# Repacking of the softmax-max rows in the score operands, with the matching mask rows of K, and the output stages split into halves

A Trainium2 kernel in raw Bass, reviewed for correctness before it was run.

## The reference

~~~python
import numpy as np
import jax
import jax.numpy as jnp
def _softmax(x, axis=-1):
    return jax.nn.softmax(x, axis=axis)
def _gelu(x):
    return jax.nn.gelu(x, approximate=True)
def _silu(x):
    return jax.nn.silu(x)
def _sigmoid(x):
    return jax.nn.sigmoid(x)
def _layernorm(x, axis=-1, eps=1e-05):
    m = jnp.mean(x, axis=axis, keepdims=True)
    v = jnp.var(x, axis=axis, keepdims=True)
    return (x - m) / jnp.sqrt(v + eps)
def _scatter_add(tgt, idx, src, axis=0):
    return tgt.at[idx].add(src)
def _segment_sum(src, seg, n):
    return jax.ops.segment_sum(src, seg, n)
kernel_name = 'mk_seq_preln_d1_jaxref_r8_666251'
def setup_inputs(seed: int=0):
    np.random.seed(seed)
    _w = jnp.asarray
    def _L0_attn_setup():
        import jax, jax.numpy as jnp
        import numpy as np
        B, S, E = (4, 256, 128)
        H, KVH = (16, 4)
        D = E // H
        QL, KVL = (64, 32)
        ROPE_BASE = 10000.0
        def _rope(x):
            d = x.shape[-1]
            inv_freq = 1.0 / ROPE_BASE ** (jnp.arange(0, d, 2, dtype=jnp.float32) / d)
            t = jnp.arange(x.shape[1], dtype=jnp.float32)
            freqs = jnp.outer(t, inv_freq)
            cos = jnp.cos(freqs)[None, :, None, :].astype(x.dtype)
            sin = jnp.sin(freqs)[None, :, None, :].astype(x.dtype)
            x1, x2 = (x[..., ::2], x[..., 1::2])
            r1 = x1 * cos - x2 * sin
            r2 = x1 * sin + x2 * cos
            return jnp.stack([r1, r2], axis=-1).reshape(x.shape)
        key = jax.random.key(seed)
        ks = jax.random.split(key, 7)
        s = 0.02
        return {'x': jax.random.normal(ks[0], (B, S, E), dtype=jnp.float32), 'Wqa': jax.random.normal(ks[1], (E, QL), dtype=jnp.float32) * s, 'Wqb': jax.random.normal(ks[2], (QL, E), dtype=jnp.float32) * s, 'Wkva': jax.random.normal(ks[3], (E, KVL), dtype=jnp.float32) * s, 'Wkvb': jax.random.normal(ks[4], (KVL, KVH * D * 2), dtype=jnp.float32) * s, 'Wout': jax.random.normal(ks[5], (E, E), dtype=jnp.float32) * s, 'bout': jax.random.normal(ks[6], (E,), dtype=jnp.float32) * s}
    _L0_attn_in = _L0_attn_setup()
    def _L0_ffn_setup():
        import jax, jax.numpy as jnp
        import numpy as np
        B, S, D_MODEL, D_FF, E, R, TOP_K = (4, 256, 128, 512, 8, 16, 2)
        key = jax.random.key(seed)
        ks = jax.random.split(key, 9)
        sd = 1.0 / np.sqrt(D_MODEL)
        return {'hidden_states': jax.random.normal(ks[0], (B, S, D_MODEL), jnp.float32), 'wi': jax.random.normal(ks[1], (D_FF, D_MODEL), jnp.float32) * sd, 'bi': jax.random.normal(ks[2], (D_FF,), jnp.float32) * 0.01, 'wo': jax.random.normal(ks[3], (D_MODEL, D_FF), jnp.float32) * (1.0 / np.sqrt(D_FF)), 'bo': jax.random.normal(ks[4], (D_MODEL,), jnp.float32) * 0.01, 'lora_A': jax.random.normal(ks[5], (E, R, D_MODEL), jnp.float32) * sd, 'lora_B': jax.random.normal(ks[6], (E, D_FF, R), jnp.float32) * 0.02, 'gate_w': jax.random.normal(ks[7], (E, D_MODEL), jnp.float32) * sd, 'gate_b': jax.random.normal(ks[8], (E,), jnp.float32) * 0.01}
    _L0_ffn_in = _L0_ffn_setup()
    _d = {'L0_attn_x': _L0_attn_in['x'], 'L0_attn_Wqa': _L0_attn_in['Wqa'], 'L0_attn_Wqb': _L0_attn_in['Wqb'], 'L0_attn_Wkva': _L0_attn_in['Wkva'], 'L0_attn_Wkvb': _L0_attn_in['Wkvb'], 'L0_attn_Wout': _L0_attn_in['Wout'], 'L0_attn_bout': _L0_attn_in['bout'], 'L0_ffn_wi': _L0_ffn_in['wi'], 'L0_ffn_bi': _L0_ffn_in['bi'], 'L0_ffn_wo': _L0_ffn_in['wo'], 'L0_ffn_bo': _L0_ffn_in['bo'], 'L0_ffn_lora_A': _L0_ffn_in['lora_A'], 'L0_ffn_lora_B': _L0_ffn_in['lora_B'], 'L0_ffn_gate_w': _L0_ffn_in['gate_w'], 'L0_ffn_gate_b': _L0_ffn_in['gate_b']}
    _x0 = _d['L0_attn_x']
    _d['L0_attn_x'] = jax.random.normal(jax.random.fold_in(jax.random.key(seed), 1), (4, 512, 128), dtype=_x0.dtype)
    del _x0
    return _d
def reference(L0_attn_x, L0_attn_Wqa, L0_attn_Wqb, L0_attn_Wkva, L0_attn_Wkvb, L0_attn_Wout, L0_attn_bout, L0_ffn_wi, L0_ffn_bi, L0_ffn_wo, L0_ffn_bo, L0_ffn_lora_A, L0_ffn_lora_B, L0_ffn_gate_w, L0_ffn_gate_b):
    def _L0_attn_ref(x, Wqa, Wqb, Wkva, Wkvb, Wout, bout):
        import jax, jax.numpy as jnp
        import numpy as np
        B, S, E = (4, 256, 128)
        H, KVH = (16, 4)
        D = E // H
        QL, KVL = (64, 32)
        ROPE_BASE = 10000.0
        def _rope(x):
            d = x.shape[-1]
            inv_freq = 1.0 / ROPE_BASE ** (jnp.arange(0, d, 2, dtype=jnp.float32) / d)
            t = jnp.arange(x.shape[1], dtype=jnp.float32)
            freqs = jnp.outer(t, inv_freq)
            cos = jnp.cos(freqs)[None, :, None, :].astype(x.dtype)
            sin = jnp.sin(freqs)[None, :, None, :].astype(x.dtype)
            x1, x2 = (x[..., ::2], x[..., 1::2])
            r1 = x1 * cos - x2 * sin
            r2 = x1 * sin + x2 * cos
            return jnp.stack([r1, r2], axis=-1).reshape(x.shape)
        b, s, _ = x.shape
        scale = D ** (-0.5)
        q = (x @ Wqa @ Wqb).reshape(b, s, H, D)
        kv = (x @ Wkva @ Wkvb).reshape(b, s, KVH, D, 2)
        k, v = (kv[..., 0], kv[..., 1])
        q = _rope(q)
        k = _rope(k)
        g = H // KVH
        k = jnp.repeat(k, g, axis=2)
        v = jnp.repeat(v, g, axis=2)
        scores = jnp.einsum('bqhd,bkhd->bhqk', q, k) * scale
        causal = jnp.triu(jnp.ones((s, s), dtype=bool), k=1)
        scores = jnp.where(causal[None, None], -jnp.inf, scores)
        w = jax.nn.softmax(scores, axis=-1)
        out = jnp.einsum('bhqk,bkhd->bqhd', w, v).reshape(b, s, E)
        return out @ Wout + bout
    def _L0_ffn_ref(hidden_states, wi, bi, wo, bo, lora_A, lora_B, gate_w, gate_b):
        import jax, jax.numpy as jnp
        import numpy as np
        B, S, D_MODEL, D_FF, E, R, TOP_K = (4, 256, 128, 512, 8, 16, 2)
        logits = jnp.einsum('bsd,ed->bse', hidden_states, gate_w) + gate_b
        scores = jax.nn.softmax(logits, axis=-1)
        top_v, top_i = jax.lax.top_k(scores, TOP_K)
        val_sum = top_v.sum(axis=-1)
        out = jnp.zeros_like(hidden_states)
        for e in range(E):
            count = (top_i == e).sum(axis=-1).astype(hidden_states.dtype)
            gate = count * val_sum
            inter = jnp.einsum('bsd,fd->bsf', hidden_states, wi) + bi + jnp.einsum('bsr,fr->bsf', jnp.einsum('bsd,rd->bsr', hidden_states, lora_A[e]), lora_B[e])
            h = jax.nn.relu(inter)
            expert_out = jnp.einsum('bsf,df->bsd', h, wo) + bo
            out = out + gate[..., None] * expert_out
        return out
    x = L0_attn_x
    x = x + _L0_attn_ref(_layernorm(x, axis=-1), L0_attn_Wqa, L0_attn_Wqb, L0_attn_Wkva, L0_attn_Wkvb, L0_attn_Wout, L0_attn_bout)
    x = x + _L0_ffn_ref(_layernorm(x, axis=-1), L0_ffn_wi, L0_ffn_bi, L0_ffn_wo, L0_ffn_bo, L0_ffn_lora_A, L0_ffn_lora_B, L0_ffn_gate_w, L0_ffn_gate_b)
    return x
_drawn_inputs = setup_inputs
def setup_inputs(seed=0):
    import zlib
    import numpy as np
    out = dict(_drawn_inputs(seed))
    spreads = {}
    factors = {'L0_attn_Wqa': 8.0,
     'L0_attn_Wqb': 8.0,
     'L0_attn_Wkva': 8.0,
     'L0_attn_Wkvb': 8.0,
     'L0_attn_Wout': 8.0,
     'L0_ffn_bi': 8.0,
     'L0_ffn_bo': 6.452,
     'L0_ffn_gate_b': 29.636,
     'L0_attn_bout': 5.313}
    for name, (base, spread) in spreads.items():
        noise = np.random.default_rng([zlib.crc32(name.encode()), seed]).standard_normal(out[name].shape)
        drawn = base * np.exp(spread * noise) if base else spread * noise
        out[name] = jnp.asarray(drawn.astype(out[name].dtype))
    for name, factor in factors.items():
        out[name] = (out[name] * factor).astype(out[name].dtype)
    return out
~~~

## The kernel before

This version passed the check below.

Parts that the change does not touch are left out, as marked.

~~~python
from contextlib import ExitStack
import concourse.bass as bass
from concourse import mybir
ALU = mybir.AluOpType
ACT = mybir.ActivationFunctionType
AX = mybir.AxisListType
F32 = mybir.dt.float32
BF16 = mybir.dt.bfloat16
P = 128
LN_EPS = 1e-5
MASKED = -1e30
SLOTS = 8
MAX_ROW = 48
NPOS = 11
MAX_UNITS = 11
EXP_UNITS = 10
MAX_LEAD = 6
BASE_AT = [(1, 9), (1, 8), (2, 9), (2, 10)]
FIRST_AT = [(2, 4), (2, 5), (2, 9), (2, 10)]
RELU_AT = [(2, 5), (2, 6), (2, 10), (3, 0)]
SECOND_AT = [(2, 6), (2, 7), (3, 0), (3, 1)]
HIDDEN_AT = [(2, 7), (2, 8), (3, 1), (3, 2)]
DOWN_AT = [(3, 3), (3, 4), (3, 5), (3, 6)]
SETUP_IDENT = 3
SETUP = 9
def max_at(n, g, p):
    if p < MAX_UNITS - MAX_LEAD:
        return n + 1, (g + 1) % 4, p + MAX_LEAD
    return n + 2, (g + 2) % 4, p - (MAX_UNITS - MAX_LEAD)
def max_place(k):
    if k == 0:
        return 0, 0, 4, P
    if k < 3:
        return 1, 2 * (k - 1), 2, 2 * P
    if k < 7:
        return 2, k - 3, 1, 3 * P
    return 3, k - 7, 1, 4 * P
# ... lines 38 to 43 left out
def bass_preln_attention_moe_lora(nc: bass.Bass, x, w_q, w_kv, w_big, rows, tables, y):
    B, _, T, E = x.shape
    S = T * P
    D = 8
    H = E // D
    G = 4
    HG = H // G
    HK = H + G
    QL = w_q.shape[0]
    KVL = w_kv.shape[0]
    NE = 8
    R = P // NE
    FC = 4
    QKV = (HK + G) * D
    SCALE = float(D) ** -0.5
    assert S == 512 and E == P and HG == 4 and T == 4
    with ExitStack() as ctx:
        def sb(name, shape, dt=F32):
            return ctx.enter_context(nc.sbuf_tensor(name, shape, dt))
        def sem(name):
            return ctx.enter_context(nc.semaphore(name))
# ... lines 65 to 97 left out
        rq = sb("rq", [P, T * H, D])
        rk = sb("rk", [P, T * G, D])
        rest_q = sb("rest_q", [P, T * H, D])
        rest_k = sb("rest_k", [P, T * G, D])
        q_parts = sb("q_parts", [P, T * H, SLOTS * D], BF16)
        k_parts = sb("k_parts", [P, T * G, 2, SLOTS * D], BF16)
        q_t = sb("q_t", [P, G, 2, S], BF16)
        k_t = sb("k_t", [P, G, 2, S], BF16)
        v_aug = sb("v_aug", [P, T, G, 32])
        neg_max = sb("neg_max", [P, T, HG])
        max_rest = sb("max_rest", [P, T, HG])
        max_parts = sb("max_parts", [P, T, HG, 3], BF16)
        max_t = sb("max_t", [6, 2, S], BF16)
        probs = sb("probs", [P, 2, EXP_UNITS, S])
        o_sb = sb("o_sb", [P, S])
        rcp = sb("rcp", [P, T, HG])
        att = sb("att", [P, T, H, D])
        x_res = sb("x_res", [P, T, E])
        x_bias = sb("x_bias", [P, T, E])
        att_t = sb("att_t", [P, S])
        x1 = sb("x1", [P, T, E])
        st2 = sb("st2", [P, T, 6])
        mv2 = sb("mv2", [P, T, 2])
        ve2 = sb("ve2", [P, T])
        rstd2 = sb("rstd2", [P, T])
# ... lines 123 to 146 left out
        max_ps = ctx.enter_context(nc.psum_tensor("max_ps", [P, 2, S], F32))
        sc_ps = ctx.enter_context(nc.psum_tensor("sc_ps", [P, 2, S], F32))
        pv_ps = ctx.enter_context(nc.psum_tensor("pv_ps", [P, S], F32))
        a_ps = ctx.enter_context(nc.psum_tensor("a_ps", [P, S], F32))
        f_ps = ctx.enter_context(nc.psum_tensor("f_ps", [P, 2, S], F32))
# ... lines 152 to 229 left out
        HEAD_START = [(stats2, 1), (hid_done, FC), (y_done, 1), (y_out, 16)]
        block = ctx.enter_context(nc.Block())
        def a_jobs(first, last):
            jobs = []
            for g in range(G):
# ... lines 235 to 245 left out
        LAST_STORES = [(0, T - 1), (T - 1, T)]
        LAST_JOBS = [("out_t", 0), ("u1_t", 0), ("ud_t", 0)]
# ... lines 248 to 269 left out
        F_PREP = [["xn1_t", "qkv0", "qkv1"], []]
        F_FFN = [["xn2_t", "router0", "c0", "c0+", "c2", "c2+"],
# ... lines 272 to 328 left out
        def _(sp):
            sp.dma_start(x_sb[:, :, :], x[0]).then_inc(x_in, 16)
            sp.dma_start(wq_in[:, :], w_q).then_inc(small_in, 16)
            sp.dma_start(wkv_in[:, :], w_kv).then_inc(small_in, 16)
            sp.dma_start(tab_sb[:, :], tables).then_inc(tab_in, 16)
            sp.dma_start(wbig[:, :], w_big).then_inc(big_in, 16)
            sp.dma_start(row_sb[:, :], rows.to_broadcast([P, 2 * E + NE])).then_inc(big_in, 16)
            def load_x(b):
                wait_from(sp, xn1_done, b)
                sp.dma_start(x_sb[:, :, :], x[b]).then_inc(x_in, 16)
            def load_residual(b):
                wait_from(sp, bias_added, b)
                sp.dma_start(x_res[:, :, :], x[b]).then_inc(xres_in, 16)
            def max_rows(n, g):
                sp.wait_ge(maxt_done, n + 1)
                for c in range(2):
                    r = 64 * c + MAX_ROW
                    sp.dma_start(q_t[r:r + 3, g, :, :], max_t[3 * c:3 * c + 3, :, :]).then_inc(max_rows_in, 16)
            def store(b):
                sp.wait_ge(y_done, b + 2)
                sp.dma_start(y[b], y_sb[:, :, :]).then_inc(y_out, 16)
            def step(b, first=False, last=False, load=True):
                for g in range(G):
                    if g == 1:
                        load_residual(b)
                        if load:
                            load_x(b + 2)
                    if not (last and g == 3):
                        max_rows(4 * b + g + 1, (g + 1) % G)
                    if g == 3 and not first:
                        store(b - 1)
            load_x(1)
            max_rows(0, 0)
            step(0, first=True)
            with sp.Fori(1, B - 2) as b:
                step(b)
            step(B - 2, load=False)
            step(B - 1, last=True, load=False)
            for t0, t1 in LAST_STORES:
                sp.wait_ge(last_y, t1)
                sp.dma_start(y[B - 1][:, t0:t1, :], y_sb[:, t0:t1, :]).then_inc(y_out, 16)
            sp.wait_ge(y_out, 16 * (B + len(LAST_STORES)))
        @block.gpsimd
        def _(pool):
            n_setup = 0
            for semaphore, count in HEAD_START:
                pool.sem_inc(semaphore, count)
            def done(ins):
                nonlocal n_setup
                ins.then_inc(setup, 1)
                n_setup += 1
            done(nc.gpsimd.memset(ident_f[:, :], 0.0))
            done(nc.gpsimd.memset(neg_half[:, :], -0.5))
            pool.wait_ge(setup, 2)
            done(nc.gpsimd.affine_select(out=ident_f[:, :], in_=ident_f[:, :], compare_op=ALU.not_equal, fill=1.0,
                                         base=0, pattern=[[-1, P]], channel_multiplier=1))
            assert n_setup == SETUP_IDENT
            def setup_others():
                for m in (ident_b, mask_b):
                    done(nc.gpsimd.memset(m[:], 0.0))
                pool.wait_ge(setup, SETUP_IDENT + 2)
                done(nc.gpsimd.affine_select(out=ident_b[:, :], in_=ident_b[:, :], compare_op=ALU.not_equal, fill=1.0,
                                             base=0, pattern=[[-1, P]], channel_multiplier=1))
                done(nc.gpsimd.affine_select(out=mask_b[:, :, :], in_=mask_b[:, :, :], compare_op=ALU.is_ge, fill=MASKED,
                                             base=0, pattern=[[0, HG], [-1, P]], channel_multiplier=1))
                done(nc.gpsimd.memset(v_aug[:, :, :, D + 1:32], 0.0))
                done(nc.gpsimd.memset(v_aug[:, :, :, D:D + 1], 1.0))
                assert n_setup == SETUP
            def rstd(stats, n, var, ve, out, chain, k, ready):
                wait_apart(pool, stats, n)
                nc.gpsimd.tensor_scalar(ve[:, :], var[:, :, 1], LN_EPS, None, ALU.add).then_inc(chain, 1)
                pool.wait_ge(chain, k)
                nc.gpsimd.tensor_tensor(out[:, :], ve[:, :], neg_half[:, :], ALU.pow).then_inc(ready, 1)
            def rstd1_of(b):
                rstd(stats1, b + 1, mv1, ve1, rstd1, c_pool, 2 * b if not isinstance(b, int) or b else 1, rstd1_done)
            def rotate_products(b, k0, k1):
                pool.wait_ge(raw_done, 2 * b + 2)
                for out, in0, in1 in rotation(0, T)[k0:k1]:
                    last = nc.gpsimd.tensor_tensor(out, in0, in1, ALU.mult)
                if k1 == 3:
                    last.then_inc(c_pool, 1)
            def rotate_sums(b):
                pool.wait_ge(c_pool, 2 * b + 1)
                pool.wait_ge(parts_done, 2 * b)
                for out, in0, in1 in rotation_sums(0, T):
                    last = nc.gpsimd.tensor_tensor(out, in0, in1, ALU.add)
                last.then_inc(rope_done, 1)
            def split_rests(b):
                pool.wait_ge(high_done, 2 * b + 1)
                nc.gpsimd.tensor_tensor(rest_q[:, :, :], rq[:, :, :], q_slots[:, :, 0, :], ALU.subtract)\
                  .then_inc(rest_done, 1)
                pool.wait_ge(high_done, 2 * b + 2)
                nc.gpsimd.tensor_tensor(rest_k[:, :, :], rk[:, :, :], k_slots[:, :, 0, 2, :], ALU.subtract)\
                  .then_inc(rest_done, 1)
            def values(b, g0, g1):
                wait_from(pool, pv_full, 4 * b + g1 - 4)
                wait_apart(pool, raw_done, 2 * b + 2)
                v = raw[:, :, HK * D:QKV].rearrange("p t (g d) -> p t g d", d=D)
                nc.gpsimd.tensor_copy(v_aug[:, :, g0:g1, 0:D], v[:, :, g0:g1, :]).then_inc(v_done, 1)
            def clear_later_keys(n, g, k):
                pr = probs[:, g % 2]
                units = [(4, 0, 4, 0), (8, 4, 8, 0), (8, 4, 8, 384), (10, 8, 10, None)]
                after, u0, u1_, col = units[k]
                wait_apart(pool, exp_done, EXP_UNITS * n + after)
                if col is None:
                    v = pr[:, u0:u1_, :].rearrange("p u (i q) -> p (u i) q", i=2)[:, :, 0:P]
                else:
                    v = pr[:, u0:u1_, col:col + P]
                nc.gpsimd.affine_select(out=v, in_=v, compare_op=ALU.is_ge, fill=0.0, base=0,
                                        pattern=[[0, 4], [1, P]], channel_multiplier=-1).then_inc(masked, 1)
            def add_out_bias(b):
                pool.wait_ge(xres_in, 16 * (b + 1))
                pool.wait_ge(big_in, 32)
                pool.wait_ge(stats2, b + 1)
                nc.gpsimd.tensor_tensor(x_bias[:, :, :], x_res[:, :, :],
                                        bout_row.rearrange("p (o d) -> p o d", o=1).to_broadcast([P, T, E]),
                                        ALU.add).then_inc(bias_added, 1)
            def rstd2_of(b):
                rstd(stats2, b + 2, mv2, ve2, rstd2, c_pool2, b + 1, rstd2_done)
            def step(b, first=False, last=False):
                for g in range(G):
                    n = 4 * b + g
# ... lines 451 to 472 left out
            setup_others()
            pool.wait_ge(tab_in, 16)
            values(0, 0, 3)
            values(0, 3, 4)
# ... lines 477 to 483 left out
        def _(act):
            def a_read(b, name, g=0):
                act.wait_ge(a_full, a_index(b, name, g) + 1)
            def raw_copy(b, j):
# ... lines 488 to 497 left out
                nc.scalar.activation(raw[:, 2 * j:2 * j + 2, :],
                                     src[:, 0:2 * QKV].rearrange("p (t c) -> p t c", t=2), ACT.Copy)\
                  .then_inc(raw_done, 1)
            def k_t_copy(n, step, slot, g):
                if slot is None:
                    act.wait_ge(first_full, (5, 7)[n])
                    src = first_k_t[n]
                else:
                    a_read(step, "k_t", slot)
                    src = a_bf
                wait_from(act, sc_full, EXP_UNITS * (n - 3))
                nc.scalar.activation(k_t[0:64, g, 0, :], src[0:64, 0:S], ACT.Copy)
                nc.scalar.activation(k_t[64:P, g, 1, :], src[64:P, 0:S], ACT.Copy).then_inc(kt_done, 1)
            def max_t_copy(n, step, slot):
                if slot is None:
                    act.wait_ge(first_full, 8)
                    src = first_max_t
                else:
                    a_read(step, "max_t", slot)
                    src = a_bf
                wait_from(act, max_rows_in, 32 * n)
                nc.scalar.activation(max_t[:, :, :], src[0:6, :].rearrange("p (a q) -> p a q", a=2), ACT.Copy)\
                  .then_inc(maxt_done, 1)
            def exp_unit(n, g, k):
                if k == 0:
                    wait_from(act, pv_full, n - 1)
                act.wait_ge(sc_full, EXP_UNITS * n + k + 1)
                nc.scalar.activation(probs[:, g % 2, k, :], sc_ps[:, k % 2, :], ACT.Exp, scale=SCALE)\
                  .then_inc(exp_done, 1)
            def o_copy(n):
                act.wait_ge(pv_full, n + 1)
                wait_from(act, att_done, n)
                nc.scalar.activation(o_sb[:, :], pv_ps[:, :], ACT.Copy).then_inc(o_copied, 1)
            def u_copy(b):
                act.wait_ge(logit_read, b + 1)
                nc.scalar.activation(u[:, :].rearrange("p (k t r) -> p k t r", k=2, t=2), router_ps[:, :, :, 0:P], ACT.Copy)\
                  .then_inc(u_copied, 1)
            def repeat_high_q(b):
                act.wait_ge(high_done, 2 * b + 1)
                nc.scalar.activation(q_slots[:, :, 1:3, :], q_slots[:, :, 0:1, :].to_broadcast([P, T * H, 2, D]), ACT.Copy)
            def repeat_mid_q(b):
                act.wait_ge(mid_done, 2 * b + 1)
                nc.scalar.activation(q_slots[:, :, 5, :], q_slots[:, :, 3, :], ACT.Copy).then_inc(repeated, 1)
            def repeat_k(b):
                act.wait_ge(parts_done, 2 * b + 2)
                nc.scalar.activation(k_slots[:, :, 1, 0:6, :], k_slots[:, :, 0, 0:6, :], ACT.Copy).then_inc(repeated, 1)
            def f_copy(b, name, out, ready):
                bank, k = f_use(b, name)
                act.wait_ge(f_full[bank], k + 1)
                nc.scalar.activation(out[:, :], f_ps[:, bank, :], ACT.Copy).then_inc(ready, 1)
            def a_copy(b, name, out):
                a_read(b + 1, name)
                nc.scalar.activation(out[:, :], a_ps[:, :], ACT.Copy).then_inc(ut_done, 1)
            def router_exp(b):
                act.wait_ge(logit_done, b + 1)
                nc.scalar.activation(ex[:, :, :], logit[:, :, :], ACT.Exp).then_inc(ex_done, 1)
            def relu(b, c, last=False):
# ... lines 555 to 561 left out
                act.wait_ge(hid_done, FC * (b + 1))
                nc.scalar.activation(relu1[:, c, :], src, ACT.Relu, bias=bi[:, c:c + 1])\
                  .then_inc(relu_done, 1)
            def ffn_task(b, g, p):
# ... lines 566 to 569 left out
                if (g, p) == (1, 6):
                    u_copy(b)
                if (g, p) == (2, 3):
                    a_copy(b, "u1_t", u1_t)
                if (g, p) == (2, 5):
                    a_copy(b, "ud_t", ud_t)
                if (g, p) in RELU_AT:
                    relu(b, RELU_AT.index((g, p)))
            def step(b, first=False, last=False):
                for g in range(G):
                    n = 4 * b + g
                    for p in range(NPOS):
                        if p == (7 if g or first else 8) and not (last and g == 3):
                            max_t_copy(n + 1, b, g)
                        if p == (2 if g else 3) and not (last and g >= 2):
                            k_t_copy(n + 2, b, g, (g + 2) % G)
                        if p < EXP_UNITS:
                            exp_unit(n, g, p)
                        if g == 0 and p == 5 and not last:
                            f_copy(b + 1, "xn1_t", xn1_t, xn1t_done)
                        if p == 4 and not (first and g == 0):
                            o_copy(n - 1)
                        if g == 0 and not last:
                            if p == 6:
                                raw_copy(b + 1, 0)
                            if p == 8:
                                raw_copy(b + 1, 1)
                        if not last and (g, p) in REPEAT_AT:
                            REPEAT_AT[g, p](b + 1)
                        if not first:
                            ffn_task(b - 1, g, p)
            REPEAT_AT = {(1, 5): repeat_high_q, (1, 8): repeat_mid_q, (1, 10): repeat_k}
            act.wait_ge(wqkv_ps, 1)
            nc.scalar.activation(wqkv[:, :], max_ps[:, 0, 0:QKV], ACT.Copy).then_inc(wqkv_done, 1)
            act.wait_ge(first_full, 1)
            nc.scalar.activation(xn1_t[:, :], first_xn1_t, ACT.Copy).then_inc(xn1t_done, 1)
            raw_copy(0, 0)
            raw_copy(0, 1)
            repeat_high_q(0)
            repeat_mid_q(0)
            repeat_k(0)
            act.wait_ge(cleared, 1)
            k_t_copy(0, -1, None, 0)
            k_t_copy(1, -1, None, 1)
# ... lines 614 to 630 left out
        def _(dve):
# ... lines 632 to 645 left out
            def stats1_of(b):
                dve.wait_ge(x_in, 16 * (b + 1))
                norm_stats(x_sb, st1, mv1, c_prep, b + 1, stats1)
            def normalise1(b, half):
                dve.wait_ge(rstd1_done, b + 1)
                wait_from(dve, xn1t_done, b)
# ... lines 652 to 691 left out
            def q_t_copy(n, step, slot, g):
# ... lines 693 to 695 left out
                else:
                    dve.wait_ge(a_full, a_index(step, "q_t", slot) + 1)
                    src = a_bf[:, :]
                wait_from(dve, sc_full, EXP_UNITS * (n - 3))
# ... lines 700 to 709 left out
            def split_max(n):
                dve.wait_ge(max_done, MAX_UNITS * (n + 1))
                wait_from(dve, maxt_done, n)
                nc.vector.tensor_copy(max_parts[:, :, :, 0], neg_max[:, :, :]).then_inc(c_max, 1)
                dve.wait_ge(c_max, 3 * n + 1)
                nc.vector.tensor_tensor(max_rest[:, :, :], neg_max[:, :, :], max_parts[:, :, :, 0], ALU.subtract)\
                  .then_inc(c_max, 1)
                dve.wait_ge(c_max, 3 * n + 2)
                nc.vector.tensor_copy(max_parts[:, :, :, 1], max_rest[:, :, :]).then_inc(c_max, 1)
                dve.wait_ge(c_max, 3 * n + 3)
                nc.vector.tensor_tensor(max_parts[:, :, :, 2], max_rest[:, :, :], max_parts[:, :, :, 1], ALU.subtract)\
                  .then_inc(max_parts_done, 1)
            def normalise_att(n, b, step, slot, g):
# ... lines 723 to 728 left out
                nc.vector.tensor_tensor(att[:, :, HG * g:HG * g + HG, :], v[:, :, :, 0:D],
                                        rcp[:, :, :].rearrange("p t (h o) -> p t h o", o=1)
                                        .to_broadcast([P, T, HG, D]), ALU.mult).then_inc(att_done, 1)
            def att_t_copy(b):
                bank, k = f_use(b, "att_t")
                dve.wait_ge(f_full[bank], k + 1)
                nc.vector.tensor_copy(att_t[:, :], f_ps[:, bank, :]).then_inc(att_t_done, 1)
            def residual(b):
                bank, k = f_use(b, "x1")
                dve.wait_ge(f_full[bank], k + 1)
                dve.wait_ge(bias_added, b + 1)
                dve.wait_ge(y_done, b + 1)
                nc.vector.tensor_tensor(x1[:, :, :], f_ps[:, bank, :].rearrange("p (t d) -> p t d", t=T),
                                        x_bias[:, :, :], ALU.add).then_inc(x1_done, 1)
            def stats2_of(b):
                dve.wait_ge(x1_done, b + 1)
                norm_stats(x1, st2, mv2, c_ffn, (ROUTER_CHAIN + 1) * b + 1, stats2)
            def normalise2(b, half):
                dve.wait_ge(rstd2_done, b + 1)
                normalise(x1, mv2, rstd2, xn2, range(2 * half, 2 * half + 2), xn2_done)
            def over(a):
                return a[:, :].rearrange("p (t o) -> p t o", o=1).to_broadcast([P, T, NE])
            ROUTER_CHAIN = 9
# ... lines 752 to 811 left out
                                        hot[:, :, :].rearrange("p t (e o) -> p t e o", o=1)
                                        .to_broadcast([P, T, NE, R]), ALU.mult).then_inc(u_done, 1)
            def hidden(b, c, last=False):
                if last:
                    dve.wait_ge(last_full, FC + c + 1)
                    src = last_hidden[c]
                else:
                    bank, k = f_use(b, f"c{c}+")
                    dve.wait_ge(f_full[bank], k + 1)
                    src = f_ps[:, bank, :]
                nc.vector.scalar_tensor_tensor(out=hid[:, c, :], in0=src, scalar=neg_bi[:, c:c + 1],
                                               in1=relu1[:, c, :], op0=ALU.max, op1=ALU.add).then_inc(hid_done, 1)
            def output_rest(b):
                dve.wait_ge(hot_done, b + 1)
                for t in range(T):
                    last = nc.vector.scalar_tensor_tensor(out=y_rest[:, t, :], in0=out_const[:, :], scalar=gate[:, t:t + 1],
                                                          in1=x1[:, t, :], op0=ALU.mult, op1=ALU.add)
                last.then_inc(rest_y_done, 1)
            def output_tile(b, t, src):
                return nc.vector.scalar_tensor_tensor(out=y_sb[:, t, :], in0=src,
                                                      scalar=gate[:, t:t + 1], in1=y_rest[:, t, :],
                                                      op0=ALU.mult, op1=ALU.add)
            def output(b):
                bank, k = f_use(b, "ffn")
                dve.wait_ge(f_full[bank], k + 1)
                dve.wait_ge(rest_y_done, b + 1)
                dve.wait_ge(y_out, 16 * (b + 1))
                for t in range(T):
                    last = output_tile(b, t, f_ps[:, bank, t * P:(t + 1) * P])
                last.then_inc(y_done, 1)
            def ffn_task(b, g, p):
                if (g, p) == (0, 7):
                    att_t_copy(b)
                if (g, p) == (0, 9):
                    residual(b)
                if (g, p) == (0, 10):
                    stats2_of(b)
                if (g, p) == (1, 1):
                    normalise2(b, 0)
                if (g, p) == (1, 2):
                    normalise2(b, 1)
                if (g, p) in ROUTER_AT:
                    task, *args = ROUTER_AT[g, p]
                    task(b, *args)
                if (g, p) in HIDDEN_AT:
                    hidden(b, HIDDEN_AT.index((g, p)))
                if (g, p) == (2, 3):
                    output_rest(b)
                if (g, p) == (3, 8):
                    output(b)
            def step(b, first=False, last=False):
                for g in range(G):
                    n = 4 * b + g
                    for p in range(NPOS):
                        if p == 5 and not (last and g == 3):
                            split_max(n + 1)
                        if (g, p) == (0, 0) and not last:
                            stats1_of(b + 1)
                        m, place, k = max_at(n, g, p)
                        if not (last and (g == 3 or g == 2 and k < MAX_LEAD)):
                            max_unit(m, place, k)
                        if p == 0 and not (last and g >= 2):
                            q_t_copy(n + 2, b, g, (g + 2) % G)
                        if p == (9 if g else 5) and not (first and g == 0):
                            normalise_att(n - 1, b if g else b - 1, b, g, (g - 1) % G)
                        if not last and (g, p) in PREP_AT:
                            task, *args = PREP_AT[g, p]
                            task(b + 1, *args)
                        if not first:
                            ffn_task(b - 1, g, p)
            ROUTER_AT = {(1, 6): [router_logits], (1, 7): [router_best], (1, 8): [router_ties], (1, 9): [router_first],
                         (1, 10): [low_rank, 0], (2, 0): [router_others], (2, 1): [router_second],
                         (2, 2): [low_rank, 1]}
            PREP_AT = {(0, 2): [normalise1, 0], (0, 3): [normalise1, 1], (1, 4): [high_q], (1, 6): [high_k],
                       (1, 7): [mid_q], (1, 8): [mid_k], (1, 9): [low_q], (1, 10): [low_k]}
            stats1_of(0)
            nc.vector.memset(q_parts[:, :, MAX_ROW:], 0.0)
            nc.vector.memset(k_parts[:, :, :, MAX_ROW:MAX_ROW + 3], 1.0)
            nc.vector.memset(k_parts[:, :, :, MAX_ROW + 3:], 0.0)
            normalise1(0, 0)
            normalise1(0, 1)
            nc.vector.memset(k_t[64:P, :, 0, :].bitcast(F32), 0.0)
            nc.vector.memset(k_t[0:64, :, 1, :].bitcast(F32), 0.0).then_inc(cleared, 1)
            rotate_first(0)
            rotate_first(1)
            high_q(0)
            high_k(0)
            rests_first()
            for task in (mid_q, mid_k, low_q, low_k):
                task(0)
            q_t_copy(0, -1, None, 0)
            dve.wait_ge(big_in, 32)
            nc.vector.tensor_scalar(neg_bi[:, :], bi, -1.0, None, ALU.mult)
            dve.wait_ge(const_ps, 1)
            nc.vector.scalar_tensor_tensor(out=out_const[:, :], in0=bo_row, scalar=2.0, in1=max_ps[:, 1, 0:E],
# ... lines 907 to 912 left out
            for k in range(MAX_LEAD):
                max_unit(1, 1, k)
            step(0, first=True)
            with dve.Fori(1, B - 1) as b:
                step(b)
# ... lines 918 to 921 left out
            residual(b)
            stats2_of(b)
            normalise2(b, 0)
            normalise2(b, 1)
            router_logits(b)
            router_best(b)
            router_ties(b)
            router_first(b)
            low_rank(b, 0)
            router_others(b)
            router_second(b)
            low_rank(b, 1)
            output_rest(b)
            for c in range(FC):
                hidden(b, c, last=True)
            dve.wait_ge(rest_y_done, b + 1)
            dve.wait_ge(y_out, 16 * (b + 1))
            for t in range(T):
                dve.wait_ge(last_full, 2 * FC + t + 1)
                output_tile(b, t, last_down[t]).then_inc(last_y, 1)
        @block.tensor
        def _(pe):
            def a_write(step, name, g=0):
                wait_from(pe, *a_previous(step, name, g))
            def f_write(b, name):
# ... lines 947 to 988 left out
            def max_unit(n, g, k):
# ... lines 990 to 995 left out
                for i in range(nh):
                    h = h0 + i
                    nc.tensor.matmul(bank[:, i, :], q_t[:, g, h // 2, t * P:(t + 1) * P], k_t[:, g, h % 2, 0:width],
                                     start=i == 0, stop=False, skip_group_check=True)
                nc.tensor.matmul(bank[:, :, width - P:width], ident_b[:, :], mask_b[:, 0:nh, :],
                                 start=False, stop=True, skip_group_check=True).then_inc(max_full, 1)
            def max_transpose(n, step, slot):
                if slot is None:
                    out, ready = first_max_t, first_full
                else:
                    a_write(step, "max_t", slot)
                    out, ready = a_bf, a_full
                pe.wait_ge(max_parts_done, n + 1)
                for pp in range(2):
                    for t in range(T):
                        last = nc.tensor.transpose(out[0:6, pp * S + t * P:pp * S + (t + 1) * P],
                                                   max_parts[:, t, 2 * pp:2 * pp + 2, :].rearrange("p h c -> p (h c)"),
                                                   ident_b[:, :])
                last.then_inc(ready, 1)
            def exp_unit(n, g, k):
                if k == 0:
                    pe.wait_ge(max_rows_in, 32 * (n + 1))
                wait_from(pe, exp_done, EXP_UNITS * n + k - 1)
                for h, j, col in exp_place(k):
                    last = nc.tensor.matmul(sc_ps[:, k % 2, col:col + S - j * P], k_t[:, g, h % 2, j * P:(j + 1) * P],
                                            q_t[:, g, h // 2, j * P:S], start=True, stop=True)
                last.then_inc(sc_full, 1)
            def weigh_values(n, b, g, k):
                j = (0, 1, 3, 2)[k]
                if k == 0:
                    wait_from(pe, o_copied, n)
                    pe.wait_ge(v_done, 2 * b + (2 if g == G - 1 else 1))
                pe.wait_ge(masked, 4 * n + k + 1)
                for h in range(HG):
                    unit, col = next((u, c) for u in range(EXP_UNITS) for hh, jj, c in exp_place(u) if (hh, jj) == (h, j))
                    last = nc.tensor.matmul(pv_ps[32 * h:32 * h + 32, j * P:S], v_aug[:, j, g, :],
                                            probs[:, g % 2, unit, col:col + S - j * P], start=k == 0, stop=k == 3,
                                            skip_group_check=True)
                if k == 3:
                    last.then_inc(pv_full, 1)
            def out_transpose(n, step, slot):
# ... lines 1037 to 1040 left out
                last.then_inc(a_full, 1)
            def f_transpose(b, name, src, ready, value):
                bank = f_write(b, name)
                pe.wait_ge(ready, value)
# ... lines 1045 to 1047 left out
            def token_major(b, name, lhs, rhs, tiles, ready, value):
# ... lines 1049 to 1054 left out
                last.then_inc(f_full[bank], 1)
            def u_transpose(b, name, src, ready):
                a_write(b + 1, name)
                pe.wait_ge(u_done, ready)
# ... lines 1059 to 1061 left out
                last.then_inc(a_full, 1)
            def base(b, c, last=False):
                out = last_hidden[c] if last else f_ps[:, f_write(b, f"c{c}"), :]
                nc.tensor.matmul(out, wi_t[:, c, :], xn2_t[:, :], start=True, stop=False, skip_group_check=True)
# ... lines 1066 to 1120 left out
            def step(b, first=False, last=False):
                for g in range(G):
                    n = 4 * b + g
                    for p in range(NPOS):
                        if p == (9 if g else 5) and not (first and g == 0):
                            out_transpose(n - 1, b, g)
                        m, place, k = max_at(n, g, p)
                        if not (last and (g == 3 or g == 2 and k < MAX_LEAD)):
                            max_unit(m, place, k)
                        if p < EXP_UNITS:
                            exp_unit(n, g, p)
                        if p < T and not (first and g == 0):
                            weigh_values(n - 1, b if g else b - 1, (g - 1) % G, p)
                        if not (last and g >= 2):
                            if p == 0:
                                q_transpose(b + (g >= 2), b, g, (g + 2) % G)
                            if p == (1 if g else 2):
                                k_transpose(b + (g >= 2), b, g, (g + 2) % G)
                        if p == (6 if g or first else 7) and not (last and g == 3):
                            max_transpose(n + 1, b, g)
                        if g == 0 and not last:
                            if p == 4:
                                xn1_transpose(b + 1)
                            if p == 6:
                                project(b + 1, 0)
                            if p == 7:
                                project(b + 1, 1)
                        if not first:
                            ffn_task(b - 1, g, p)
            pe.wait_ge(small_in, 32)
            nc.tensor.matmul(max_ps[:, 0, 0:P], wq_in[:, 0:P], wq_in[:, P:2 * P], start=True, stop=True)
            nc.tensor.matmul(max_ps[:, 0, P:QKV], wkv_in[:, 0:P], wkv_in[:, P:P + QKV - P], start=True, stop=True)\
              .then_inc(wqkv_ps, 1)
            pe.wait_ge(setup, SETUP_IDENT)
            pe.wait_ge(xn1_done, 1)
            for t in range(T):
                last = nc.tensor.transpose(first_xn1_t[:, t * P:(t + 1) * P], xn1[:, t, :], ident_f[:, :])
            last.then_inc(first_full, 1)
            pe.wait_ge(wqkv_done, 1)
# ... lines 1160 to 1165 left out
            last.then_inc(const_ps, 1)
            pe.wait_ge(setup, SETUP)
            pe.wait_ge(cleared, 1)
            q_transpose(0, -1, None, 0)
            k_transpose(0, -1, None, 0)
# ... lines 1171 to 1215 left out
def kernel(**inputs):
# ... lines 1217 to 1221 left out
    B, S, E = x.shape
    T = S // P
    G, D = 4, 8
    H = E // D
    NE, R, _ = w["L0_ffn_lora_A"].shape
    F = w["L0_ffn_wi"].shape[0]
    FC = F // P
# ... lines 1229 to 1238 left out
    rank = np.tile(np.arange(NE, 0, -1, dtype=np.float32), (P, 1))
# ... lines 1240 to 1257 left out
    args = [nc.dram_tensor(k, v.shape, mybir.dt.from_np(v.dtype), kind="ExternalInput").ap() for k, v in arrays.items()]
    y = nc.dram_tensor("y", (B, P, T, E), F32, kind="ExternalOutput").ap()
# ... lines 1260 to 1263 left out
~~~

## The change

The change puts the split row maxima of all four heads of a group into one 12-row transpose, so that PE runs four transposes instead of eight and ScalarE copies 512 columns instead of 1024. Both heads of a pair now keep their max rows in partitions 48–53 of `q_t`, and constant ones in `k_t` pick the right three rows for each head. GpSimd builds the constant lower half of `k_t` for odd heads during setup. VectorE's `output_rest` and `output` are split into two halves in adjacent slots, and the transpose and copy of the maxima sit at the same slots in every group.

~~~diff
--- before.py
+++ after.py
@@ -21,9 +21,9 @@
 SECOND_AT = [(2, 6), (2, 7), (3, 0), (3, 1)]
 HIDDEN_AT = [(2, 7), (2, 8), (3, 1), (3, 2)]
 DOWN_AT = [(3, 3), (3, 4), (3, 5), (3, 6)]
 SETUP_IDENT = 3
-SETUP = 9
+SETUP = 12
 def max_at(n, g, p):
     if p < MAX_UNITS - MAX_LEAD:
         return n + 1, (g + 1) % 4, p + MAX_LEAD
     return n + 2, (g + 2) % 4, p - (MAX_UNITS - MAX_LEAD)
@@ -106,9 +106,9 @@
         v_aug = sb("v_aug", [P, T, G, 32])
         neg_max = sb("neg_max", [P, T, HG])
         max_rest = sb("max_rest", [P, T, HG])
         max_parts = sb("max_parts", [P, T, HG, 3], BF16)
-        max_t = sb("max_t", [6, 2, S], BF16)
+        max_t = sb("max_t", [3 * HG, S], BF16)
         probs = sb("probs", [P, 2, EXP_UNITS, S])
         o_sb = sb("o_sb", [P, S])
         rcp = sb("rcp", [P, T, HG])
         att = sb("att", [P, T, H, D])
@@ -340,11 +340,10 @@
                 wait_from(sp, bias_added, b)
                 sp.dma_start(x_res[:, :, :], x[b]).then_inc(xres_in, 16)
             def max_rows(n, g):
                 sp.wait_ge(maxt_done, n + 1)
-                for c in range(2):
-                    r = 64 * c + MAX_ROW
-                    sp.dma_start(q_t[r:r + 3, g, :, :], max_t[3 * c:3 * c + 3, :, :]).then_inc(max_rows_in, 16)
+                for pp in range(2):
+                    sp.dma_start(q_t[MAX_ROW:MAX_ROW + 6, g, pp, :], max_t[6 * pp:6 * pp + 6, :]).then_inc(max_rows_in, 16)
             def store(b):
                 sp.wait_ge(y_done, b + 2)
                 sp.dma_start(y[b], y_sb[:, :, :]).then_inc(y_out, 16)
             def step(b, first=False, last=False, load=True):
@@ -390,8 +389,14 @@
                 done(nc.gpsimd.affine_select(out=ident_b[:, :], in_=ident_b[:, :], compare_op=ALU.not_equal, fill=1.0,
                                              base=0, pattern=[[-1, P]], channel_multiplier=1))
                 done(nc.gpsimd.affine_select(out=mask_b[:, :, :], in_=mask_b[:, :, :], compare_op=ALU.is_ge, fill=MASKED,
                                              base=0, pattern=[[0, HG], [-1, P]], channel_multiplier=1))
+                lower = k_t[0:64, :, 1, :]
+                done(nc.gpsimd.memset(lower, 1.0))
+                for base, step in ((-(MAX_ROW + 3), 1), (MAX_ROW + 5, -1)):
+                    pool.wait_ge(setup, n_setup)
+                    done(nc.gpsimd.affine_select(out=lower, in_=lower, compare_op=ALU.is_ge, fill=0.0, base=base,
+                                                 pattern=[[0, G], [0, S]], channel_multiplier=step))
                 done(nc.gpsimd.memset(v_aug[:, :, :, D + 1:32], 0.0))
                 done(nc.gpsimd.memset(v_aug[:, :, :, D:D + 1], 1.0))
                 assert n_setup == SETUP
             def rstd(stats, n, var, ve, out, chain, k, ready):
@@ -515,9 +520,9 @@
                 else:
                     a_read(step, "max_t", slot)
                     src = a_bf
                 wait_from(act, max_rows_in, 32 * n)
-                nc.scalar.activation(max_t[:, :, :], src[0:6, :].rearrange("p (a q) -> p a q", a=2), ACT.Copy)\
+                nc.scalar.activation(max_t[:, :], src[0:3 * HG, 0:S], ACT.Copy)\
                   .then_inc(maxt_done, 1)
             def exp_unit(n, g, k):
                 if k == 0:
                     wait_from(act, pv_full, n - 1)
@@ -578,9 +583,9 @@
             def step(b, first=False, last=False):
                 for g in range(G):
                     n = 4 * b + g
                     for p in range(NPOS):
-                        if p == (7 if g or first else 8) and not (last and g == 3):
+                        if p == 7 and not (last and g == 3):
                             max_t_copy(n + 1, b, g)
                         if p == (2 if g else 3) and not (last and g >= 2):
                             k_t_copy(n + 2, b, g, (g + 2) % G)
                         if p < EXP_UNITS:
@@ -820,26 +825,28 @@
                     dve.wait_ge(f_full[bank], k + 1)
                     src = f_ps[:, bank, :]
                 nc.vector.scalar_tensor_tensor(out=hid[:, c, :], in0=src, scalar=neg_bi[:, c:c + 1],
                                                in1=relu1[:, c, :], op0=ALU.max, op1=ALU.add).then_inc(hid_done, 1)
-            def output_rest(b):
+            def output_rest(b, half):
                 dve.wait_ge(hot_done, b + 1)
-                for t in range(T):
+                for t in range(2 * half, 2 * half + 2):
                     last = nc.vector.scalar_tensor_tensor(out=y_rest[:, t, :], in0=out_const[:, :], scalar=gate[:, t:t + 1],
                                                           in1=x1[:, t, :], op0=ALU.mult, op1=ALU.add)
-                last.then_inc(rest_y_done, 1)
+                if half == 1:
+                    last.then_inc(rest_y_done, 1)
             def output_tile(b, t, src):
                 return nc.vector.scalar_tensor_tensor(out=y_sb[:, t, :], in0=src,
                                                       scalar=gate[:, t:t + 1], in1=y_rest[:, t, :],
                                                       op0=ALU.mult, op1=ALU.add)
-            def output(b):
+            def output(b, half):
                 bank, k = f_use(b, "ffn")
                 dve.wait_ge(f_full[bank], k + 1)
                 dve.wait_ge(rest_y_done, b + 1)
                 dve.wait_ge(y_out, 16 * (b + 1))
-                for t in range(T):
+                for t in range(2 * half, 2 * half + 2):
                     last = output_tile(b, t, f_ps[:, bank, t * P:(t + 1) * P])
-                last.then_inc(y_done, 1)
+                if half == 1:
+                    last.then_inc(y_done, 1)
             def ffn_task(b, g, p):
                 if (g, p) == (0, 7):
                     att_t_copy(b)
                 if (g, p) == (0, 9):
@@ -855,11 +862,15 @@
                     task(b, *args)
                 if (g, p) in HIDDEN_AT:
                     hidden(b, HIDDEN_AT.index((g, p)))
                 if (g, p) == (2, 3):
-                    output_rest(b)
+                    output_rest(b, 0)
+                if (g, p) == (2, 4):
+                    output_rest(b, 1)
                 if (g, p) == (3, 8):
-                    output(b)
+                    output(b, 0)
+                if (g, p) == (3, 9):
+                    output(b, 1)
             def step(b, first=False, last=False):
                 for g in range(G):
                     n = 4 * b + g
                     for p in range(NPOS):
@@ -885,14 +896,13 @@
             PREP_AT = {(0, 2): [normalise1, 0], (0, 3): [normalise1, 1], (1, 4): [high_q], (1, 6): [high_k],
                        (1, 7): [mid_q], (1, 8): [mid_k], (1, 9): [low_q], (1, 10): [low_k]}
             stats1_of(0)
             nc.vector.memset(q_parts[:, :, MAX_ROW:], 0.0)
-            nc.vector.memset(k_parts[:, :, :, MAX_ROW:MAX_ROW + 3], 1.0)
-            nc.vector.memset(k_parts[:, :, :, MAX_ROW + 3:], 0.0)
+            nc.vector.memset(k_parts[:, :, :, MAX_ROW:], 0.0)
+            nc.vector.memset(k_parts[:, :, 0, MAX_ROW:MAX_ROW + 3], 1.0)
             normalise1(0, 0)
             normalise1(0, 1)
-            nc.vector.memset(k_t[64:P, :, 0, :].bitcast(F32), 0.0)
-            nc.vector.memset(k_t[0:64, :, 1, :].bitcast(F32), 0.0).then_inc(cleared, 1)
+            nc.vector.memset(k_t[64:P, :, 0, :].bitcast(F32), 0.0).then_inc(cleared, 1)
             rotate_first(0)
             rotate_first(1)
             high_q(0)
             high_k(0)
@@ -930,9 +940,10 @@
             low_rank(b, 0)
             router_others(b)
             router_second(b)
             low_rank(b, 1)
-            output_rest(b)
+            output_rest(b, 0)
+            output_rest(b, 1)
             for c in range(FC):
                 hidden(b, c, last=True)
             dve.wait_ge(rest_y_done, b + 1)
             dve.wait_ge(y_out, 16 * (b + 1))
@@ -1005,13 +1016,11 @@
                 else:
                     a_write(step, "max_t", slot)
                     out, ready = a_bf, a_full
                 pe.wait_ge(max_parts_done, n + 1)
-                for pp in range(2):
-                    for t in range(T):
-                        last = nc.tensor.transpose(out[0:6, pp * S + t * P:pp * S + (t + 1) * P],
-                                                   max_parts[:, t, 2 * pp:2 * pp + 2, :].rearrange("p h c -> p (h c)"),
-                                                   ident_b[:, :])
+                for t in range(T):
+                    last = nc.tensor.transpose(out[0:3 * HG, t * P:(t + 1) * P],
+                                               max_parts[:, t, :, :].rearrange("p h c -> p (h c)"), ident_b[:, :])
                 last.then_inc(ready, 1)
             def exp_unit(n, g, k):
                 if k == 0:
                     pe.wait_ge(max_rows_in, 32 * (n + 1))
@@ -1135,9 +1144,9 @@
                             if p == 0:
                                 q_transpose(b + (g >= 2), b, g, (g + 2) % G)
                             if p == (1 if g else 2):
                                 k_transpose(b + (g >= 2), b, g, (g + 2) % G)
-                        if p == (6 if g or first else 7) and not (last and g == 3):
+                        if p == 6 and not (last and g == 3):
                             max_transpose(n + 1, b, g)
                         if g == 0 and not last:
                             if p == 4:
                                 xn1_transpose(b + 1)
~~~

## The check

The check is the build for the chip, then a run in the instruction-level simulator with its race detector on. The run must end, and the outputs must be finite and agree with the reference within bounds. The ways it can end:

A. it passes
B. a data race: two accesses to the same memory (SBUF, PSUM or DRAM) that nothing orders, a PSUM bank conflict among them
C. a semaphore race: a wait that different increments can meet, or an increment or clear that is not ordered with a wait and can change what the wait sees
D. deadlock or hang: instructions wait on each other for ever, whether the build finds the cycle, the simulator stops, or the run times out
E. NaN or inf turns up in an output or on the way
F. wrong values: finite, but they differ from the reference by more than the check allows
G. a read of memory that was never written or still holds another tile's data, or an access out of bounds
H. the build refuses the kernel: no space, an operand or instruction that the hardware rules do not allow, or a check of the builder such as low-precision accumulation
I. the chip stops the program with an error

## The review, before the run

**Layout of the max rows.** `max_parts[:, t, :, :]` flattened as `(h c)` puts head h, part c at row 3h+c. The DMA `q_t[MAX_ROW:MAX_ROW + 6, g, pp, :]` from `max_t[6 * pp:6 * pp + 6, :]` therefore puts head 2pp in rows 48–50 and head 2pp+1 in rows 51–53.

For even heads, `k_t[0:64, g, 0]` comes from copy 0 of `k_parts`, which is 1 at 48–50 and 0 from 51. `k_t[64:P, :, 0]` is cleared by VectorE.

For odd heads, the lower half is the constant from GpSimd. The first select keeps p − 51 ≥ 0 and the second keeps 53 − p ≥ 0, so ones remain at 51–53 exactly. Copy 1 of `k_parts` is 0 from column 48, and `q_t` rows 112 and up are 0. Each head gets its own maximum.

**Max pass.** The maxima need `q_t` rows 48–53 to be zero before the DMA. The old layout dirtied rows 48–50 and 112–114, so `q_t_copy` already had to restore such rows. Its source is `a_bf[:, :]`, all partitions, with `q_parts[:, :, MAX_ROW:]` zero. The copy itself is not shown.

**GpSimd constants.** `setup` receives 3 + 2 + 2 + 3 + 2 = 12 increments, which equals `SETUP`. The waits inside the loop are for 8 and 9, exactly the increments issued by then, so each select follows its producer. PE runs `pe.wait_ge(setup, SETUP)` before its first Q/K transposes and any use of `k_t`. ScalarE's `k_t_copy` waits on `first_full` from those transposes, so it too follows the GpSimd writes. Nothing else writes `k_t[0:64, :, 1]`.

**`max_t` and `max_rows_in`.** Two DMAs still give 32 per group. `wait_from(act, max_rows_in, 32 * n)` guards reuse of `max_t`, and `pe.wait_ge(max_rows_in, 32 * (n + 1))` guards the exponent matmuls. Both waits need the full count, so partial DMA increments cannot meet them early.

**Moved slots.** In group 0 the PE order on `a_ps` stays q_t (0), k_t (2), out_t (5), max_t (now 6), so the unchanged job indices hold. At slot 6 `max_transpose` needs `split_max` and `normalise_att` from VectorE's slot 5. Those need only PE and ScalarE work from slot 5 or earlier. ScalarE's `raw_copy` at slot 6 waits on `project`, which now follows `max_transpose` on PE, and this closes no cycle.

**Split outputs.** `rest_y_done` and `y_done` are still raised once per batch, by the second half. Later completions already covered earlier ones on one engine in the old four-tile loops. `residual` waits `y_done >= b + 1`, so `y_rest` is not rewritten while `output(b - 1, 1)` reads it. The FFN bank is released at (3, 9), still before the next step's first write to it, `att_t` at (0, 6). The epilogue calls both halves.

**Shapes and rules.** The transpose outputs are [12, 128] bf16 in one bank. `max_t` takes 1 KiB per partition instead of 2. The select pattern `[[0, G], [0, S]]` matches `lower`. No unwritten row is read.

**Least trusted place.** `nc.vector.memset(k_parts[:, :, :, MAX_ROW:], 0.0)` is followed directly by `nc.vector.memset(k_parts[:, :, 0, MAX_ROW:MAX_ROW + 3], 1.0)`. The old pair was disjoint. The new pair overlaps in 3 columns of copy 0, and no semaphore lies between them.

This is a write after a write on one in-order engine. The Trainium skill's VectorE page says the next op does not start until the pipe empties, and its measured hazard is a read after a write. Accumulating matmuls on PE also overwrite one PSUM region without waits. The values should therefore come out right. The open question is whether the detector accepts same-engine write order on VectorE, and no visible line of the old kernel settles it. PE reads these bytes only after `cleared`, a later VectorE completion, so no cross-engine race remains.

A 0.63, B 0.24, C 0.01, D 0.03, E 0.01, F 0.04, G 0.01, H 0.02, I 0.01

Forecast: A

## The result

The version failed with a data race.

~~~text
RaceCondition: Single-core race (core 0)
WRITE(k_parts) without proper synchronization with prior op WRITE(k_parts) which is DVE instruction #10, but this WRITE is only synchronized with DVE instructions through #4.
Prior Instruction I-1109 : DVE Memset out=[dt.uint32@k_parts_set+24:[[1024, 128], [32, 32], [1, 8]]] mode=Const constant=0 
Current Instruction I-1110 : DVE Memset out=[dt.bfloat16@k_parts_set+48:[[2048, 128], [128, 16], [1, 3]]] mode=Const constant=16256 
~~~

## The repair

A later version passed the same check. Against the failing version:

~~~diff
--- before.py
+++ after.py
@@ -891,20 +891,21 @@
                         if not first:
                             ffn_task(b - 1, g, p)
             ROUTER_AT = {(1, 6): [router_logits], (1, 7): [router_best], (1, 8): [router_ties], (1, 9): [router_first],
                          (1, 10): [low_rank, 0], (2, 0): [router_others], (2, 1): [router_second],
                          (2, 2): [low_rank, 1]}
             PREP_AT = {(0, 2): [normalise1, 0], (0, 3): [normalise1, 1], (1, 4): [high_q], (1, 6): [high_k],
                        (1, 7): [mid_q], (1, 8): [mid_k], (1, 9): [low_q], (1, 10): [low_k]}
             stats1_of(0)
             nc.vector.memset(q_parts[:, :, MAX_ROW:], 0.0)
-            nc.vector.memset(k_parts[:, :, :, MAX_ROW:], 0.0)
             nc.vector.memset(k_parts[:, :, 0, MAX_ROW:MAX_ROW + 3], 1.0)
+            nc.vector.memset(k_parts[:, :, 0, MAX_ROW + 3:], 0.0)
+            nc.vector.memset(k_parts[:, :, 1, MAX_ROW:], 0.0)
             normalise1(0, 0)
             normalise1(0, 1)
             nc.vector.memset(k_t[64:P, :, 0, :].bitcast(F32), 0.0).then_inc(cleared, 1)
             rotate_first(0)
             rotate_first(1)
             high_q(0)
             high_k(0)
             rests_first()
             for task in (mid_q, mid_k, low_q, low_k):
~~~

## Why

The fault is this pair in VectorE's setup:

`nc.vector.memset(k_parts[:, :, :, MAX_ROW:], 0.0)`
`nc.vector.memset(k_parts[:, :, 0, MAX_ROW:MAX_ROW + 3], 1.0)`

The first clears columns 48–63 of both copies. The second puts ones into columns 48–50 of copy 0, bytes that the first has just written. The first carries no `then_inc`, and there is no `dve.wait_ge` between the two lines. Only their place in VectorE's program relates them.

The message matches these lines by arithmetic. One partition of `k_parts` holds 16 × 2 × 64 = 2048 bf16 elements, or 1024 words of 4 bytes. The prior instruction writes uint32 from word 24, which is bf16 column 48. It takes 32 rows with a step of 32 words, 8 words each, so 16 columns in each of the 16 × 2 rows.

The current instruction writes bf16 from element 48, in 16 rows with a step of 128, 3 elements each. A step of 128 skips copy 1. Its constant 16256 is 0x3F80, which is 1.0 in bf16.

The overlap is therefore 16 × 3 = 48 elements in each of 128 partitions, 6144 in all. The prior operation is DVE instruction #10, and VectorE had synchronised with its own instructions only through #4. The detector does not count issue order on VectorE as an order between two writes.

In the version before, the pair was `MAX_ROW:MAX_ROW + 3` and `MAX_ROW + 3:`. Those ranges share no byte, so the same lack of a wait passed. The new layout needs different values in the two copies, and the change expressed that as a fill with a patch on top.

The repair writes three disjoint ranges:

- copy 0, columns 48–50, ones;
- copy 0, columns 51–63, zeros;
- copy 1, columns 48–63, zeros.

Together they cover what the old pair covered, with the same intended values, and no element is written twice. The order of the three no longer matters. This cures the race; it does not merely hide it. The zero range that starts at column 51 begins at byte 102 of its row, which is not a multiple of 4. By the Trainium skill's page "VectorE: DVE Perf Modes", such a range has no uint32 form, so widening would not carry it back over column 50. The passing version before had a range with the same start.

The repair consists only of these lines. The rest of the change stayed as it was and passed: the 12-row transpose, the new `max_t`, the GpSimd constants in `k_t`, `SETUP = 12`, the moved slots and the split outputs have nothing to do with the fault.

Another repair would keep the overlapping pair, give the first memset a `then_inc`, and make VectorE wait for it before the second. That is not run. The evidence does not show which instruction is #4, since `norm_stats` is left out, nor what values the failing version would have produced.

## On a chip

Nothing shown settles whether the chip would go wrong. The Trainium skill's page "VectorE: DVE Perf Modes" says the next op waits for the pipe to drain, but also that an op that is not held starts earlier, and that the drain is no fence for data visibility; its measured damage is a read after a write, and it reports no case of two writes. By the code, if the zeros did land last, columns 48–50 of copy 0 would lose their ones, and the even heads would lose their max subtraction in every batch, because these columns are set only once.

## The review in hindsight

The review found the right pair, counted the overlap of 3 columns, saw that "no semaphore lies between them", gave B 0.24, and then forecast A. The step that went wrong is the weighing. "The values should therefore come out right" answers a question about values, and no run shows it false. The check also asks whether anything orders two accesses to the same bytes; the review named this as "The open question" and still let the answer about values decide the forecast.

Two assumptions carried the forecast. One, left open but leaned on, was that issue order on VectorE counts as order. The page it cited also says that the drain is not a data-visibility fence and that an op that is not held starts earlier, and the review mentions neither. The other was the comparison with accumulating matmuls on PE, a different engine writing PSUM, which says nothing about VectorE in SBUF.

The visible code leaned the other way. The old pair was cut at `MAX_ROW + 3`, and its writes did not meet. On VectorE, `split_max` waits on `c_max` between dependent steps. On GpSimd, the new loop over `lower` has `pool.wait_ge(setup, n_setup)` before each overwrite. Those are read-after-write cases too, so they are not proof. Still, the new memset pair was the one place on VectorE that the review found with overlap and no wait, and that should have tipped the forecast.

The other areas it closed held up: the repair left them alone and passed.

## What to carry to other kernels

When a change turns disjoint fills into a fill followed by a patch, compare the byte ranges and look for a semaphore between the two writes, even on one engine. The run above shows that the race detector did not take VectorE's issue order as ordering two writes to the same bytes. For two writes by VectorE in SBUF, splitting the fill into ranges that do not overlap removes the need for a wait between those writes; what reads them later still needs its own.
